# A change to a kernel

A Trainium2 kernel in raw Bass. Each change is traced through the code before it is run; then its result is given, and at the end why.

## The inputs

From the reference program:

~~~python
kernel_name = 'mk_recurrent_d1_jaxref_r4_2a51d3'
~~~

The reference program's inputs, by name, type and shape:

~~~text
L0_attn_x: float32 [8, 512, 512]
L0_attn_Wq: float32 [512, 256]
L0_attn_Wk: float32 [512, 256]
L0_attn_Wkg1: float32 [512, 16]
L0_attn_Wkg2: float32 [16, 256]
L0_attn_bkg2: float32 [256]
L0_attn_Wv: float32 [512, 512]
L0_attn_Wg: float32 [512, 512]
L0_attn_bg: float32 [512]
L0_attn_Wo: float32 [512, 512]
L0_attn_ln1_w: float32 [512]
L0_attn_ln2_w: float32 [512]
L0_attn_W1: float32 [512, 1408]
L0_attn_W3: float32 [512, 1408]
L0_attn_W2: float32 [1408, 512]
L0_ffn_U: float32 [8, 512, 64]
L0_ffn_V: float32 [8, 64, 512]
L0_ffn_W1: float32 [512, 512]
L0_ffn_b1: float32 [512]
L0_ffn_W2: float32 [512, 8]
L0_ffn_b2: float32 [8]
~~~

## The kernel

This version passes the check below. Parts that the changes do not touch are left out, as marked.

~~~python
from contextlib import ExitStack
import concourse.bass as bass
from concourse import mybir
F32 = mybir.dt.float32
F32R = mybir.dt.float32r
ALU = mybir.AluOpType
ACT = mybir.ActivationFunctionType
AX = mybir.AxisListType.X
EXP_LN_SET = "natural_log_exp_and_others"
SILU_SET = "silu_and_others"
P = 128
EPS = 1e-5
GATE_SCALE = 1.0 / 16.0
class Counts:
    def __init__(self, nc, ctx, prefix):
        self.nc, self.ctx, self.prefix, self.sems, self.per = nc, ctx, prefix, {}, {}
    def add(self, name, per=1, ctx=None):
# ... lines 18 to 20 left out
    def sem(self, name):
        return self.sems[name]
    def at(self, name, i, k=None):
        per = self.per[name]
        return self.sems[name], i * per + (per + (per if k is None else k))
# ... lines 26 to 29 left out
        for name, sem in self.sems.items():
            eng.sem_inc(sem, self.per[name])
class Regions:
    def __init__(self, counts, name, regions, order, early=()):
        self.counts, self.name, self.regions = counts, name, regions
        self.where, used = {}, [0] * len(regions)
        for n, result in enumerate(order):
            r = n % len(regions)
            used[r] += 1
            self.where[result] = (r, used[r], 1 if early and result not in early else 0)
        for r, n in enumerate(used):
            counts.add(f"{name}{r}_ready", n)
            counts.add(f"{name}{r}_taken", n)
    def region(self, result):
        return self.regions[self.where[result][0]]
    def ready_sem(self, result):
        return self.counts.sem(f"{self.name}{self.where[result][0]}_ready")
    def taken_sem(self, result):
        return self.counts.sem(f"{self.name}{self.where[result][0]}_taken")
    def value(self, what, result, i, less, before):
        r, k, bodies = self.where[result]
        name = f"{self.name}{r}_{what}"
        return self.counts.at(name, i, k - less + (bodies - before) * self.counts.per[name])
    def free(self, result, i):
        return self.value("taken", result, i, 1, 0)
    def ready(self, result, i):
        return self.value("ready", result, i, 0, 0)
    def ready_before(self, result, i):
        return self.value("ready", result, i, 0, 1)
    def taken(self, result, i):
        return self.value("taken", result, i, 0, 0)
    def taken_before(self, result, i):
        return self.value("taken", result, i, 0, 1)
def pass_over(pe, ring, results, i):
    for result in results:
        pe.wait_ge(*ring.free(result, i))
        pe.sem_inc(ring.ready_sem(result), 1)
        pe.sem_inc(ring.taken_sem(result), 1)
def bcast(ap, axis, n):
    shape = list(ap.shape)
    shape.insert(axis, n)
    return ap.unsqueeze(axis).broadcast_to(shape)
def product3(pe, out, terms, first=True, last=True):
    end = len(terms) - 1
    for n, ((lh, ll), (rh, rl)) in enumerate(terms):
        pe.matmul(out, lh, rh, start=first and n == 0, stop=False)
        pe.matmul(out, lh, rl, start=False, stop=False)
        ins = pe.matmul(out, ll, rh, start=False, stop=last and n == end)
    return ins
def loop(eng, n, first, body, peel=False):
    loop_parts(eng, n, {None: first}, lambda i, ahead: body(i, lambda: ahead(None)), peel)
def loop_parts(eng, n, parts, body, peel=False, before=None, skip=None, first=True):
    for part, work in parts.items() if first else ():
# ... lines 83 to 128 left out
def attention_weights(nc, ctx, KT, D, KD, RANK):
    def sb(name, shape, dt=F32):
        return ctx.enter_context(nc.sbuf_tensor("a_" + name, shape, dt))[:]
# ... lines 132 to 138 left out
def prepare_attention_weights(nc, ctx, pool, w, Wq, Wk, Wkg1, Wkg2, bkg2, Wv, Wg, bg, Wo, ln1_w):
# ... lines 140 to 142 left out
    def step(ins):
        steps[0] += 1
        ins.then_inc(s_step, 1)
        pool.wait_ge(s_step, steps[0])
    step(pool.memset(w["wkg2"].bitcast(F32), 0.0))
    RANK, KD = Wkg2.shape
# ... lines 149 to 159 left out
    for at in (0, 32):
        step(pool.tensor_copy(w["wkg2"][at:at + RANK, :], small))
    step(pool.tensor_tensor(w["wkg2"][64:64 + RANK, :], small, w["wkg2"][0:RANK, :].bitcast(F32), ALU.subtract))
    for n, (name, src, kt) in enumerate(jobs):
# ... lines 164 to 168 left out
        if name == "wv":
            heads = s.rearrange("p (a b) -> p a b", b=32)
            step(pool.tensor_tensor(w["fold"][:, :, 0:16], heads[:, :, 0:16], heads[:, :, 16:32], ALU.add))
            for half in (8, 4, 2, 1):
                step(pool.tensor_tensor(w["fold"][:, :, 0:half], w["fold"][:, :, 0:half],
                                        w["fold"][:, :, half:2 * half], ALU.add))
            step(pool.tensor_scalar(w["mean"], w["fold"][:, :, 0], 1.0 / 32, None, ALU.mult))
            step(pool.tensor_tensor(heads, heads, bcast(w["mean"], 2, 32), ALU.subtract))
        if name != "wo":
            step(pool.tensor_scalar(s, s, w["ln1"][:, kt:kt + 1], None, ALU.mult))
        hi, lo = (part[:, kt, 0:cols] for part in w[name])
        step(pool.tensor_copy(hi, s))
        step(pool.tensor_tensor(lo, s, hi.bitcast(F32), ALU.subtract))
def phase_f(nc, outer, background, consts, shared, x, U, V, W1, b1, W2, b2, xn_d, r1_d, gate_d):
    ident, eps = consts[0], consts[-1]
    NB, T, D = x.shape
    KT, TT = D // P, T // P
    E, R = U.shape[0], U.shape[2]
    ctx = ExitStack()
    with ctx:
        def sb(name, shape, dt=F32):
            return ctx.enter_context(nc.sbuf_tensor("f_" + name, shape, dt))[:]
        w1 = [sb(f"w1{a}", [P, KT, D], F32R) for a in ("hi", "lo")]
        vt = [sb(f"vt{a}", [P, KT, E * R], F32R) for a in ("hi", "lo")]
        ut = [sb(f"ut{a}", [P, KT, D], F32R) for a in ("hi", "lo")]
        CT = P // KT
        w2 = sb("w2", [P, KT, CT])
        partial = sb("partial", [P, T])
        b1_sb, b2_sb = sb("b1", [P, KT]), sb("b2", [P, E])
        xt = sb("xt", [P, TT, D])
        xn, u_in, gate = shared
        xn_hl = [sb(f"xn{a}", [P, KT, T], F32R) for a in ("hi", "lo")]
        h1 = sb("h1", [P, KT, T])
        assert T == E * R == KT * P == TT * P
        alpha = h1
        vx = alpha_b = gate
        vx_hl = [sb(f"vx{a}", [P, KT, T], F32R) for a in ("hi", "lo")]
        stats, mv = sb("stats", [P, TT, 6]), sb("mv", [P, TT, 2])
        rstd, r1 = sb("rstd", [P, TT]), sb("r1", [P, TT])
# ... lines 208 to 214 stand in the diff
        w1_pieces = [(w1_in[:, k, :], w1[0][:, k, :], w1[1][:, k, :]) for k in range(KT)]
# ... lines 216 to 228 stand in the diff
        def _(pool):
            background(ctx, pool)
        @block.sync
        def _(sp):
            count.credits(sp)
            def load(i):
                sp.wait_ge(*turn.ready_before(f"xn{LAST}", i))
                sp.dma_start(xt, row(x, i).rearrange("o (tt p) d -> p (o tt) d", p=P)).then_inc(count.sem("x_in"), 16)
            def weights(_):
# ... lines 238 to 241 left out
                sp.dma_start(w2[:, :, 0:E], W2.rearrange("(kt p) e -> p kt e", p=P)).then_inc(s_small, 16)
# ... lines 243 to 247 left out
            def store_xn(i):
                sp.wait_ge(*turn.taken(f"xn{LAST}", i))
                sp.dma_start(row(xn_d, i).rearrange("o p m t -> p (o m) t"), xn).then_inc(count.sem("xn_out"), 16)
# ... lines 251 to 254 left out
            def body(i, ahead):
                ahead("x")
                ahead("r1")
                ahead("xn")
            loop_parts(sp, NB, {"x": load, "weights": weights, "r1": store_r1, "xn": store_xn}, body)
# ... lines 260 to 264 left out
        def _(dve):
            def norm(i):
# ... lines 267 to 275 left out
                dve.tensor_tensor(r1, mv[:, :, 1], rstd, ALU.mult).then_inc(count.sem("m2"), 1)
                dve.wait_ge(*count.at("m2", i, 1))
                dve.tensor_tensor(r1, r1, rstd, ALU.mult).then_inc(count.sem("m2"), 1)
                for t in range(TT):
                    dve.tensor_scalar(xt[:, t, :], xt[:, t, :], mv[:, t, 0:1], rstd[:, t:t + 1],
                                                    ALU.subtract, ALU.mult).then_inc(count.sem("norm"), 1)
            def split(i):
                dve.wait_ge(*dense.ready_before(f"v{LAST}", i))
                for m in range(KT):
                    dve.wait_ge(*turn.taken(f"xn{m}", i))
                    dve.tensor_copy(xn_hl[0][:, m, :], xn[:, m, :]).then_inc(count.sem("xnhi"), 1)
                    dve.wait_ge(*count.at("xnhi", i, m + 1))
                    dve.tensor_tensor(xn_hl[1][:, m, :], xn[:, m, :],
                                                    xn_hl[0][:, m, :].bitcast(F32), ALU.subtract).then_inc(count.sem("xnlo"), 1)
            def split_weights(pieces, first):
                for n, (src, hi, lo) in enumerate(pieces, first):
                    dve.wait_ge(s_whi, n + 1)
                    dve.tensor_tensor(lo, src, hi.bitcast(F32), ALU.subtract).then_inc(s_wlo, 1)
            def zeros(_):
                dve.memset(w2, 0.0).then_inc(s_zero, 1)
            def w1_parts(_):
                split_weights(w1_pieces, 0)
            def vu_parts(_):
                split_weights(vu_pieces, KT)
# ... lines 300 to 309 stand in the diff
                dve.wait_ge(*count.at("softmax", i, 2))
                dve.tensor_tensor(logit, logit, bcast(top, 2, E), ALU.subtract).then_inc(count.sem("softmax"), 1)
                dve.wait_ge(*count.at("exp", i))
                dve.tensor_reduce(top, logit, AX, ALU.add).then_inc(count.sem("softmax"), 1)
                dve.wait_ge(*count.at("softmax", i, 4))
                dve.reciprocal(top, top).then_inc(count.sem("softmax"), 1)
                dve.wait_ge(*count.at("softmax", i, 5))
                dve.tensor_tensor(alpha.rearrange("p t (e r) -> p t e r", r=R), bcast(logit, 3, R),
                                                 bcast(bcast(top, 2, E), 3, R), ALU.mult).then_inc(count.sem("alpha"), 1)
                ahead("split")
                dve.wait_ge(*dense.ready_before(f"u{LAST}", i))
                for m in range(KT):
                    dve.wait_ge(*turn.taken(f"alpha{m}", i))
                    dve.wait_ge(*dense.ready(f"v{m}", i))
                    dve.tensor_tensor(vx[:, m, :], dense.region(f"v{m}"), alpha_b[:, m, :],
                                                          ALU.mult).then_inc(dense.taken_sem(f"v{m}"), 1)
                    dve.wait_ge(*dense.taken(f"v{m}", i))
                    dve.tensor_copy(vx_hl[0][:, m, :], vx[:, m, :]).then_inc(count.sem("vxhi"), 1)
                    dve.wait_ge(*count.at("vxhi", i, m + 1))
                    dve.tensor_tensor(vx_hl[1][:, m, :], vx[:, m, :],
                                                    vx_hl[0][:, m, :].bitcast(F32), ALU.subtract).then_inc(count.sem("vxlo"), 1)
            loop_parts(dve, NB, {"zeros": zeros, "norm": norm, "w1": w1_parts, "split": split, "vu": vu_parts}, body)
        @block.scalar
        def _(act):
            def norm(i):
                act.preload_act_table_set(EXP_LN_SET)
                act.wait_ge(*count.at("mv", i))
                act.activation(rstd, mv[:, :, 1], ACT.Ln, bias=eps).then_inc(count.sem("rstd"), 1)
                act.wait_ge(*count.at("rstd", i, 1))
                act.activation(rstd, rstd, ACT.Exp, scale=-0.5).then_inc(count.sem("rstd"), 1)
                act.wait_ge(*count.at("m2", i))
                act.activation(r1, r1, ACT.Ln, bias=eps).then_inc(count.sem("r1"), 1)
                act.wait_ge(*count.at("r1", i, 1))
                act.activation(r1, r1, ACT.Exp, scale=-0.5).then_inc(count.sem("r1"), 1)
            def fill_xn(i):
                act.wait_ge(*count.at_before("xn_out", i))
                act.wait_ge(*count.at_before("xnlo", i))
                for m in range(KT):
                    act.wait_ge(*turn.ready(f"xn{m}", i))
                    act.activation(xn[:, m, :], turn.region(f"xn{m}"), ACT.Copy).then_inc(turn.taken_sem(f"xn{m}"), 1)
            def hidden(i):
                for m in range(KT):
                    act.wait_ge(*dense.ready(f"h{m}", i))
                    act.activation(h1[:, m, :], dense.region(f"h{m}"), ACT.Relu,
                                                       bias=b1_sb[:, m:m + 1]).then_inc(dense.taken_sem(f"h{m}"), 1)
            def w1_parts(_):
                act.wait_ge(s_w1, 16)
                for src, hi, lo in w1_pieces:
                    act.activation(hi, src, ACT.Copy).then_inc(s_whi, 1)
                act.wait_ge(s_small, 48)
            def vu_parts(_):
                for n, (src, hi, lo) in enumerate(vu_pieces):
                    act.wait_ge(s_turned, n + 1)
                    act.activation(hi, src, ACT.Copy).then_inc(s_whi, 1)
            def body(i, ahead):
# ... lines 365 to 373 stand in the diff
                    act.wait_ge(*turn.ready(f"alpha{m}", i))
                    act.activation(alpha_b[:, m, :], turn.region(f"alpha{m}"), ACT.Copy).then_inc(turn.taken_sem(f"alpha{m}"), 1)
                ahead("h")
                for m in range(KT):
                    act.wait_ge(*dense.ready(f"u{m}", i))
                    act.activation(gate[:, m, :], dense.region(f"u{m}"), ACT.Silu).then_inc(dense.taken_sem(f"u{m}"), 1)
                act.wait_ge(*dense.taken(f"u{LAST}", i))
                act.dma_start(row(gate_d, i).rearrange("o p m t -> p (o m) t"), gate).then_inc(count.sem("gate_out"), 16)
            loop_parts(act, NB, {"norm": norm, "w1": w1_parts, "xn": fill_xn, "h": hidden, "vu": vu_parts},
                       body)
        @block.tensor
        def _(pe):
            def turn_weights(_):
                pe.wait_ge(*turn.taken(f"xn{LAST}", 0))
                for w, (s_in, need, src) in enumerate(((s_v, 16, v_in), (s_u, 16 * KT, u_in))):
                    pe.wait_ge(s_in, need)
                    for m in range(KT):
                        if w > 0:
                            pe.wait_ge(s_wlo, KT + m + 1)
                        for k in range(KT):
                            ins = pe.transpose(turned[m][:, k * P:(k + 1) * P], src[:, k, m * P:(m + 1) * P], ident)
                        ins.then_inc(s_turned, 1)
                pe.wait_ge(s_wlo, KT + len(vu_pieces))
            def turn_row(i):
                pe.wait_ge(*count.at("norm", i))
                for m in range(KT):
                    pe.wait_ge(*turn.free(f"xn{m}", i))
                    ps = turn.region(f"xn{m}")
                    for t in range(TT):
                        ins = pe.transpose(ps[:, t * P:(t + 1) * P], xt[:, t, m * P:(m + 1) * P], ident)
                    ins.then_inc(turn.ready_sem(f"xn{m}"), 1)
            def linear(i, name, w, src, blocks, split=None):
                for m in blocks:
                    pe.wait_ge(*dense.free(f"{name}{m}", i))
                ps = [dense.region(f"{name}{m}") for m in blocks]
                for k in range(KT):
                    if split:
                        pe.wait_ge(*count.at(split, i, k + 1))
                    for n, m in enumerate(blocks):
                        ins = product3(pe, ps[n], [(tuple(a[:, k, m * P:(m + 1) * P] for a in w),
                                                    tuple(a[:, k, :] for a in src))], first=k == 0, last=k == LAST)
                        if k == LAST:
                            ins.then_inc(dense.ready_sem(f"{name}{m}"), 1)
            def hidden(i):
                linear(i, "h", w1, xn_hl, (0,), "xnlo")
                for m in range(1, KT):
                    linear(i, "h", w1, xn_hl, (m,))
            def body(i, ahead):
                pe.wait_ge(*dense.taken(f"h{LAST}", i))
                pe.wait_ge(*dense.free("logit", i))
                ps = dense.region("logit")
                for k in range(KT):
                    ins = pe.matmul(ps[k * CT:(k + 1) * CT, :], w2[:, k, :], h1[:, k, :], start=True, stop=True,
# ... lines 427 to 439 stand in the diff
                pe.wait_ge(*count.at("alpha", i))
                for m in range(KT):
                    pe.wait_ge(*turn.free(f"alpha{m}", i))
                    ps = turn.region(f"alpha{m}")
                    for t in range(TT):
                        ins = pe.transpose(ps[:, t * P:(t + 1) * P], alpha[:, t, m * P:(m + 1) * P], ident)
                    ins.then_inc(turn.ready_sem(f"alpha{m}"), 1)
                ahead("h")
                linear(i, "u", ut, vx_hl, (0,), "vxlo")
                for m in range(1, KT):
                    linear(i, "u", ut, vx_hl, (m,))
            parts = {"xn": turn_row, "h": hidden, "vu": turn_weights}
# ... lines 452 to 460 stand in the diff
            loop_parts(pe, NB, parts, body, before=before, skip=skip)
        return count.at("gate_out", NB - 1)
def phase_a(nc, outer, consts, gate_stored, shared, w, xn_d, r1_d, xmid_d):
    ident, hmask, causal, avg32, _, ones, eps = consts
    NB, _, KT, T = xn_d.shape
    D = KT * P
    KD = w["wkg2"].shape[1]
    GR = KD // P
    NC = T // P
    KH, VH = 16, 32
# ... lines 471 to 475 left out
    with ctx:
        def sb(name, shape, dt=F32):
            return ctx.enter_context(nc.sbuf_tensor("a_" + name, shape, dt))[:]
        def pair(name, shape):
            return [sb(name + part, shape, F32R) for part in ("hi", "lo")]
        wkg1, wq, wk, wv, wg, wo = (w[name] for name in ("wkg1", "wq", "wk", "wv", "wg", "wo"))
        RANK = wkg1[0].shape[2]
        wkg2, bkg2_sb, bg_sb = w["wkg2"], w["bkg2"], w["bg"]
        xn, xa, gsilu = shared
        xa_hl = pair("xa", [P, KT, T])
        r1 = sb("r1", [P, T])
        u = sb("u", [P, T], F32R)
        shape = [P, GR * NC, P]
        k_sb, q_sb = flat(w["stage"]).rearrange("p (c t) -> p c t", t=P), sb("q", shape)
# ... lines 490 to 496 stand in the diff
        qxd = sb("qxd", [P, GR * NC * 4, 2, H32])
        a_sb = [sb(f"a{n}", [P, 2, GR, 2, P]) for n in range(2)]
        kt_sb = flat(w["fold"]).rearrange("p (g t) -> p g t", g=GR)
        state = [sb(f"state{n}", [P, GR, HG * VH]) for n in range(2)]
        sq, oc, rn = sb("sq", [P, QD, P]), sb("oc", [P, QD, P]), sb("rn", [P, QD, P])
        og_hl = pair("og", [P, KT, T])
        psum = [ctx.enter_context(nc.psum_tensor(f"a_ps{b}", [P, 512], F32))[:] for b in range(4)]
        ps_att = [ctx.enter_context(nc.psum_tensor(f"a_att{n}", [P, 2, GR, 2, P], F32))[:] for n in range(2)]
        count = Counts(nc, ctx, "a")
# ... lines 506 to 512 stand in the diff
            count.add(name, per)
        count.add("xmid_out", 16, outer)
        zs, values = [f"z{g}" for g in range(GR)], [f"v{c}" for c in range(NC)]
        gates, outs = [f"g{m}" for m in range(KT)], [f"o{m}" for m in range(KT)]
        assert GR == 2 and NC == 4
        order = [(None, ["kt0"]), ("k0", ["k0"]), (None, ["ds0", "kt1"]), ("k1", ["k1"]),
                 (None, ["ds1", "var0", "kt2"]), ("q0", ["q0"]), ("q1", ["q1"]), (None, ["ds2", "var1"]),
                 ("u", ["u"]), (None, ["var2"]), ("z", zs), ("v0", values[:1]),
                 (None, ["var3"]), ("v1", values[1:]), ("g", gates),
                 (None, outs), ("body", [])]
        early = {part: results for part, results in order if part}
        late = {order[n + 1][0]: results for n, (part, results) in enumerate(order) if not part}
        dense = Regions(count, "dense", psum[0:3], sum((results for _, results in order), []), sum(early.values(), []))
        att = Regions(count, "att", ps_att, [f"{c}_{n}" for c in range(NC) for n in range(2)])
        mix = Regions(count, "mix", psum[3:4], list(range(NC)))
        LAST = KT - 1
        s_next = ctx.enter_context(nc.semaphore("a_next"))
        parity, s_parity = sb("parity", [P, 2]), ctx.enter_context(nc.semaphore("a_parity"))
# ... lines 531 to 534 left out
        def _(sp):
# ... lines 536 to 542 left out
            def body(i, ahead):
                ahead("xa")
                sp.wait_ge(*count.at_before("xmid_out", i))
                sp.dma_start(xn, row(xn_d, i).rearrange("o p m t -> p (o m) t")).then_inc(count.sem("xn_in"), 16)
# ... lines 547 to 551 left out
            loop_parts(sp, NB, {"xa": load}, body, skip=next_phase, first=False)
            sp.wait_ge(s_next, 16)
        @block.vector
        def _(dve):
            def split(i):
                for m in range(KT):
                    dve.wait_ge(*count.at("xahi", i, m + 1))
                    dve.tensor_tensor(xa_hl[1][:, m, :], xa[:, m, :],
                                                    xa_hl[0][:, m, :].bitcast(F32), ALU.subtract).then_inc(count.sem("xalo"), 1)
            def inner_gate(i):
                dve.wait_ge(*dense.ready("u", i))
# ... lines 563 to 566 left out
                dve.tensor_tensor(u[32:32 + RANK], ps, u[0:RANK].bitcast(F32), ALU.subtract).then_inc(dense.taken_sem("u"), 1)
            def sum_gates(i):
                def group(buf, g):
                    return flat(buf[:, g * NC:(g + 1) * NC, :])
                for g in range(GR):
                    dve.wait_ge(*count.at("absz", i, g + 1))
                    dve.wait_ge(*dense.ready(f"z{g}", i))
                    dve.tensor_scalar(group(neg, g), dense.region(f"z{g}"),
                                                          bkg2_sb[:, g:g + 1], 0.0, ALU.add, ALU.min).then_inc(dense.taken_sem(f"z{g}"), 1)
                for g in range(GR):
                    dve.wait_ge(*dense.taken(f"z{g}", i))
                    dve.wait_ge(*count.at("softz", i, g + 1))
                    dve.tensor_tensor(group(neg, g), group(neg, g), group(soft, g), ALU.subtract).then_inc(count.sem("logg"), 1)
                    dve.wait_ge(*count.at("logg", i, g + 1))
                    for gc in range(g * NC, (g + 1) * NC):
                        dve.tensor_tensor_scan(cum[:, gc, :], ones, neg[:, gc, :], 0.0, ALU.mult,
                                                            ALU.add).then_inc(count.sem("cum"), 1)
                dve.wait_ge(*count.at("cum", i))
                for dst, n, ref in ((lv64, P, H64 - 1), (lv32, H64, H32 - 1), (dq, H32, H32 // 2 - 1)):
                    cv = flat(cum).rearrange("p (b t) -> p b t", t=n)
                    dv = flat(dst).rearrange("p (b t) -> p b t", t=n)
                    at = cv[:, :, ref]
                    dve.tensor_tensor(dv, cv, bcast(at, 2, n), ALU.subtract).then_inc(count.sem("offs"), 1)
            def weigh_upper(i):
                dve.wait_ge(*dense.taken(f"q{GR - 1}", i))
                for name, buf, n, spread in (("64", lv64, P, qx64), ("32", lv32, H64, qx32)):
                    def halves(ap, part):
                        return flat(ap).rearrange("p (b a t) -> p b a t", a=2, t=n // 2)[:, :, part, :]
                    dve.wait_ge(*count.at("e" + name, i, 1))
                    dve.tensor_tensor(halves(buf, 0), halves(buf, 0), halves(k_sb, 0),
                                      ALU.mult).then_inc(count.sem("m" + name), 1)
                    dve.wait_ge(*count.at("e" + name, i, 2))
                    for odd in range(2):
                        dve.scalar_tensor_tensor(spread[:, :, odd, :], halves(buf, 1), parity[:, odd:odd + 1],
                                                 halves(q_sb, 1), ALU.mult, ALU.mult).then_inc(count.sem("m" + name), 1)
            def weigh_last(i):
                dve.wait_ge(*count.at("edk", i))
                dve.tensor_tensor(dk, dk, k_sb, ALU.mult).then_inc(count.sem("mdk"), 1)
                dve.wait_ge(*count.at("edq", i))
                def blocks(ap):
                    return flat(ap).rearrange("p (b t) -> p b t", t=H32)
# ... lines 608 to 613 stand in the diff
                dve.tensor_tensor(parity, parity, hmask[:, 4:6], ALU.add).then_inc(s_parity, 1)
                dve.wait_ge(s_parity, 2)
                dve.tensor_tensor(parity, parity, hmask[:, 6:8], ALU.add).then_inc(s_parity, 1)
                dve.wait_ge(s_parity, 3)
                dve.memset(u.bitcast(F32), 0.0)
                for ps in ps_att:
                    for strip in range(2):
                        dve.memset(ps[:, strip], 0.0)
            def body(i, ahead):
                ahead("split")
                for c in range(NC):
                    if c > 0:
                        dve.wait_ge(*mix.ready(c - 1, i))
                    for n in range(2):
                        dve.wait_ge(*att.ready(f"{c}_{n}", i))
                        ps = att.region(f"{c}_{n}").rearrange("p s g o t -> p (s g o) t")
                        dve.tensor_tensor(a_sb[n].rearrange("p s g o t -> p (s g o) t"), ps, bcast(causal, 1, 4 * GR),
                                          ALU.mult).then_inc(att.taken_sem(f"{c}_{n}"), 1)
                    if c + 1 < NC:
                        new, old = state[(c + 1) % 2], state[c % 2]
                        dve.wait_ge(*dense.ready(f"ds{c}", i))
                        ds = dense.region(f"ds{c}")[:, 0:GR * 2 * VH].rearrange("p (g o v) -> p g o v", g=GR, v=VH)
                        for g in range(GR):
                            ins = dve.tensor_tensor(new[:, g, :].rearrange("p (h o v) -> p h o v", o=2, v=VH),
                                                    bcast(ds[:, g], 1, HG // 2),
                                                    bcast(hmask.rearrange("p (h o) -> p h o", o=2), 3, VH), ALU.mult)
                            if g == 0:
                                ins.then_inc(count.sem("first"), 1)
                        ins.then_inc(dense.taken_sem(f"ds{c}"), 1)
                        if c > 0:
                            dve.wait_ge(*count.at("first", i, c + 1))
                            dve.wait_ge(*dense.taken(f"ds{c}", i))
                            dve.wait_ge(*count.at("decay", i))
                            for g in range(GR):
                                gc = g * NC + c
                                dve.scalar_tensor_tensor(new[:, g, :], old[:, g, :],
                                                                        decay[:, gc:gc + 1], new[:, g, :],
                                                                        ALU.mult, ALU.add).then_inc(count.sem("state"), 1)
                            dve.wait_ge(*count.at("state", i, GR * c))
                    else:
                        ahead("u")
                    if c > 0:
                        gated(i, c - 1)
                ahead("gates")
# ... lines 658 to 663 stand in the diff
                    dve.tensor_tensor(xn[:, m, :], dense.region(f"o{m}"), xn[:, m, :],
                                                          ALU.add).then_inc(dense.taken_sem(f"o{m}"), 1)
            def gated(i, c):
                dve.wait_ge(*count.at("rn", i, c + 1))
                dve.tensor_tensor(rn, rn, oc, ALU.mult).then_inc(count.sem("og"), 1)
                dve.wait_ge(*dense.taken(f"g{LAST}", i))
                dve.wait_ge(*count.at("og", i, 2 * c + 1))
                dve.tensor_tensor(rn, rn, gsilu[:, :, tokens(c)], ALU.mult).then_inc(count.sem("og"), 1)
                dve.wait_ge(*count.at("og", i, 2 * c + 2))
                dve.tensor_copy(og_hl[0][:, :, tokens(c)], rn).then_inc(count.sem("oghi"), 1)
                dve.wait_ge(*count.at("oghi", i, c + 1))
# ... lines 675 to 681 stand in the diff
                pool.wait_ge(*count.at("xa_in", i))
# ... lines 683 to 695 stand in the diff
        def _(act):
            def half(buf, n, part):
                return flat(buf).rearrange("p (b a t) -> p b a t", a=2, t=n // 2)[:, :, part, :]
            def split(i):
                act.wait_ge(*dense.ready_before(f"g{LAST}", i))
                for m in range(KT):
                    act.wait_ge(*count.at("xa", i, m + 1))
                    act.activation(xa_hl[0][:, m, :], xa[:, m, :], ACT.Copy).then_inc(count.sem("xahi"), 1)
            def fill(name, buf, g, scale):
                def part(i):
                    act.wait_ge(*dense.ready(f"{name}{g}", i))
                    act.activation(flat(buf[:, g * NC:(g + 1) * NC, :]),
                                                            dense.region(f"{name}{g}"), ACT.Copy, scale=scale).then_inc(dense.taken_sem(f"{name}{g}"), 1)
                return part
            def soft_gates(i):
                def group(g):
                    return flat(soft[:, g * NC:(g + 1) * NC, :])
                for g in range(GR):
                    act.wait_ge(*dense.ready(f"z{g}", i))
                    ps = dense.region(f"z{g}")
                    act.activation(group(g), ps, ACT.Abs, bias=bkg2_sb[:, g:g + 1]).then_inc(count.sem("absz"), 1)
                for g in range(GR):
                    act.wait_ge(*count.at("absz", i, g + 1))
                    act.activation(group(g), group(g), ACT.Exp, scale=-1.0).then_inc(count.sem("expz"), 1)
                    act.wait_ge(*count.at("expz", i, g + 1))
                    act.activation(group(g), group(g), ACT.Ln, bias=1.0).then_inc(count.sem("softz"), 1)
            def value(i, c):
                act.wait_ge(*dense.ready(f"v{c}", i))
                act.activation(v_tok[:, c, :], dense.region(f"v{c}"), ACT.Copy).then_inc(dense.taken_sem(f"v{c}"), 1)
            def exponentials(i):
                for n, (name, buf, length) in enumerate((("e64", lv64, P), ("e32", lv32, H64))):
                    act.wait_ge(*count.at("offs", i, n + 1))
                    for part, sign in ((0, -1), (1, 1)):
                        b = half(buf, length, part)
                        act.activation(b, b, ACT.Exp, scale=sign * GATE_SCALE).then_inc(count.sem(name), 1)
                    if n > 0:
                        value(i, n)
                act.wait_ge(*count.at("offs", i, 3))
                act.activation(dk, dq, ACT.Exp, scale=-GATE_SCALE).then_inc(count.sem("edk"), 1)
# ... lines 735 to 743 stand in the diff
                act.preload_act_table_set(SILU_SET)
                if isinstance(i, int) and i == 0:
                    act.wait_ge(*gate_stored)
                act.wait_ge(*count.at_before("oglo", i))
                for m in range(KT):
                    act.wait_ge(*dense.ready(f"g{m}", i))
                    act.activation(gsilu[:, m, :], dense.region(f"g{m}"), ACT.Silu,
                                                       bias=bg_sb[:, m:m + 1]).then_inc(dense.taken_sem(f"g{m}"), 1)
                act.preload_act_table_set(EXP_LN_SET)
            def body(i, ahead):
                ahead("split")
                for c in range(NC):
                    if c + 1 < NC:
                        act.wait_ge(*dense.ready(f"kt{c}", i))
                        act.activation(flat(kt_sb), dense.region(f"kt{c}")[:, 0:GR * P],
                                                            ACT.Copy).then_inc(dense.taken_sem(f"kt{c}"), 1)
                    for part in (("k0",), ("k1",), ("q0", "q1"), ())[c]:
                        ahead(part)
                    if c > 0:
                        inverse_deviation(i, c - 1)
                    act.wait_ge(*mix.ready(c, i))
# ... lines 765 to 768 left out
                    act.activation(flat(oc), ps, ACT.Copy).then_inc(mix.taken_sem(c), 1)
                ahead("z")
                ahead("v0")
                inverse_deviation(i, NC - 1)
                ahead("exponentials")
                ahead("g")
                act.wait_ge(*dense.taken(f"o{LAST}", i))
                act.dma_start(row(xmid_d, i).rearrange("o p m t -> p (o m) t"), xn).then_inc(count.sem("xmid_out"), 16)
            def inverse_deviation(i, c):
                act.wait_ge(*dense.ready(f"var{c}", i))
# ... lines 779 to 781 left out
                act.activation(flat(rn), ps, ACT.Ln, bias=eps).then_inc(dense.taken_sem(f"var{c}"), 1)
                act.wait_ge(*dense.taken(f"var{c}", i))
                act.activation(rn, rn, ACT.Exp, scale=-0.5).then_inc(count.sem("rn"), 1)
            parts = {"split": split}
            for name, buf, scale in (("k", k_sb, VH ** -0.5), ("q", q_sb, 1.0)):
                for g in range(GR):
                    parts[f"{name}{g}"] = fill(name, buf, g, scale)
# ... lines 789 to 792 left out
        def _(pe):
            def linear(i, name, w, src, m):
                pe.wait_ge(*dense.free(f"{name}{m}", i))
                ps = dense.region(f"{name}{m}")
                product3(pe, ps, [
                    (tuple(a[:, k, m * P:(m + 1) * P] for a in w), tuple(a[:, k, :] for a in src)) for k in range(KT)]).then_inc(dense.ready_sem(f"{name}{m}"), 1)
            def weights(i, c):
                for n in range(2):
                    pe.wait_ge(*att.free(f"{c}_{n}", i))
# ... lines 802 to 812 left out
                for g in range(GR):
                    gc = g * NC + c
                    q64, q32, qd = qx64[:, gc], qx32[:, 2 * gc:2 * gc + 2], qxd[:, 4 * gc:4 * gc + 4]
                    for s, at, keys, q in ((0, H64, lv64, q64), (H32, H64, lv64, q64), (H64, H64 + H32, lv32, q32[:, 1]),
# ... lines 817 to 819 left out
                        for strip in range(4):
                            ins = block_product(strip, g, s, at, keys, q)
                            if g == GR - 1 and (s, at) == (0, 0) and strip == 1:
                                ins.then_inc(att.ready_sem(f"{c}_0"), 1)
                ins.then_inc(att.ready_sem(f"{c}_1"), 1)
            def variance(i, c):
                pe.wait_ge(*count.at("sq", i, c + 1))
                pe.wait_ge(*dense.free(f"var{c}", i))
                ps = dense.region(f"var{c}")
                pe.matmul(ps, avg32, flat(sq), start=True, stop=True).then_inc(dense.ready_sem(f"var{c}"), 1)
            def keys(i):
                pe.wait_ge(*dense.free("k0", i))
                ps = dense.region("k0")
                for k in range(KT):
                    pe.wait_ge(*count.at("xalo", i, k + 1))
                    ins = product3(pe, ps, [(tuple(a[:, k, 0:P] for a in wk), tuple(a[:, k, :] for a in xa_hl))],
                                   first=k == 0, last=k == LAST)
                ins.then_inc(dense.ready_sem("k0"), 1)
            def inner_gate(i):
                pe.wait_ge(*dense.free("u", i))
# ... lines 840 to 857 left out
            def body(i, ahead):
                weights(i, 0)
                for c in range(NC):
                    gcs = [g * NC + c for g in range(GR)]
                    if c + 1 < NC:
# ... lines 863 to 865 left out
                        for g in range(GR):
                            ins = pe.transpose(ps[:, g * P:(g + 1) * P], khat[:, gcs[g], :], ident)
# ... lines 868 to 874 left out
                        for g in range(GR):
                            for strip in range(4):
                                n, at = 2 * VH, H32 * strip
                                h = g * HG + 2 * strip
                                ins = pe.matmul(ps[at:at + H32, g * n:(g + 1) * n], kt_sb[:, g, at:at + H32],
# ... lines 880 to 901 left out
                    for h in range(QD * HQ):
                        quad, j = h // HQ, h % HQ
                        strip, odd = h % HG // 2, h % 2
                        ins = pe.matmul(ps[VH * j:VH * (j + 1), quad, :], v_tok[:, c, VH * h:VH * (h + 1)],
# ... lines 906 to 923 left out
def phase_m(nc, consts, xmid_stored, shared, x, xmid_d, gate_d, W1, W3, W2, ln2_w, out):
    ident, avg_all, eps = consts[0], consts[4], consts[-1]
    NB, _, KT, T = xmid_d.shape
    D, F = W1.shape
    FT = F // P
    TT = T // P
# ... lines 930 to 932 left out
    with ctx:
        def sb(name, shape, dt=F32):
            return ctx.enter_context(nc.sbuf_tensor("m_" + name, shape, dt))[:]
# ... lines 936 to 948 left out
        psum = [ctx.enter_context(nc.psum_tensor(f"m_ps{b}", [P, 512], F32))[:] for b in range(8)]
        count = Counts(nc, ctx, "m")
# ... lines 951 to 957 left out
        turned = [f"t{t}" for t in range(TT)]
        dense = Regions(count, "dense", psum[1:4], late + early, early)
# ... lines 960 to 974 left out
        def _(sp):
# ... lines 976 to 986 left out
            def body(i, ahead):
# ... lines 988 to 1005 left out
        def _(dve):
            def weights(j):
                if j >= FT:
                    return
                for n in range(3 * j, 3 * j + 3):
                    _, scale, hi, lo = jobs[n]
# ... lines 1012 to 1015 left out
                for n in range(3 * j, 3 * j + 3):
                    _, scale, hi, lo = jobs[n]
                    dve.wait_ge(s_whi, n + 1)
                    dve.tensor_tensor(lo, stage[n % STAGES], hi.bitcast(F32), ALU.subtract).then_inc(s_wlo, 1)
            def scale(i):
# ... lines 1021 to 1039 left out
            def body(i, ahead):
# ... lines 1041 to 1073 left out
        def _(act):
            def weights(j):
                if j >= FT:
                    return
                for n in range(3 * j, 3 * j + 3):
                    _, scale, hi, _ = jobs[n]
# ... lines 1080 to 1117 left out
            def body(i, ahead):
# ... lines 1119 to 1149 left out
        def _(pe):
# ... lines 1151 to 1155 left out
            def up(i, j, parts=(0, 1)):
                for n in parts:
# ... lines 1158 to 1161 left out
                    for k in range(KT):
# ... lines 1163 to 1168 left out
                        ins = pe.matmul(ps, wl, xh, start=False, stop=k == KT - 1)
                    ins.then_inc(dense.ready_sem(f"{ab}{j}"), 1)
            def down(i, j):
# ... lines 1172 to 1174 left out
                for m in range(KT):
# ... lines 1176 to 1182 left out
                    ins = pe.matmul(ps, ll, rh, start=False, stop=j == FT - 1)
# ... lines 1184 to 1187 left out
            def turn(i, t):
                pe.wait_ge(*acc.free(f"t{t}", i))
                ps = acc.region(f"t{t}")
                for m in range(KT):
                    pe.wait_ge(*count.at("y", i, m + 1))
                    ins = pe.transpose(ps[:, m * P:(m + 1) * P], gate[:, m, t * P:(t + 1) * P], ident)
                ins.then_inc(acc.ready_sem(f"t{t}"), 1)
            def body(i, ahead):
# ... lines 1196 to 1222 left out
def build(nc, x, Wq, Wk, Wkg1, Wkg2, bkg2, Wv, Wg, bg, Wo, ln1_w, ln2_w, W1, W3, W2, U, V, fW1, fb1, fW2, fb2, out):
    NB, T, D = x.shape
    KT = D // P
# ... lines 1226 to 1229 left out
    with ExitStack() as ctx:
# ... lines 1231 to 1234 left out
        shared = [ctx.enter_context(nc.sbuf_tensor(n, [P, KT, T], F32))[:] for n in ("row0", "row1", "row2")]
# ... lines 1236 to 1257 left out
~~~

## The check

Each version is built for the chip and then run in the instruction-level simulator with its race detector on. The run must end, and the outputs must be finite and agree with the reference within bounds. A version can fail by a data race, a semaphore race, a deadlock, NaN or inf, wrong values, a read of memory that it has not written, or a refusal by the build. The simulator fills memory that was never written with NaN and refuses most reads of bytes that still belong to an earlier tile.

## Change 1, to the kernel above

~~~diff
--- before.py
+++ after.py
@@ -208,7 +208,7 @@
         logit, top = sb("logit", [P, TT, E]), sb("top", [P, TT])
         psum = [ctx.enter_context(nc.psum_tensor(f"f_ps{b}", [P, 512], F32))[:] for b in range(8)]
         w1_in, v_in = h1, gate
-        turned = psum[0:4]
+        turned = [psum[n] for n in (0, 1, 2, 7)]
         s_w1, s_v, s_u, s_small, s_turned, s_whi, s_wlo, s_next, s_zero = (
             ctx.enter_context(nc.semaphore(f"fw_{n}"))
             for n in ("w1", "v", "u", "small", "turned", "hi", "lo", "next", "zero"))
@@ -216,13 +216,13 @@
         vu_pieces = [(turned[m], w[0][:, m, :], w[1][:, m, :]) for w in (vt, ut) for m in range(KT)]
         count = Counts(nc, ctx, "f")
         for name, per in (("stats", TT), ("mv", TT), ("rstd", 2), ("m2", 2), ("r1", 2), ("norm", TT),
-                          ("xnhi", KT), ("xnlo", KT), ("softmax", 5), ("exp", 1), ("alpha", 1), ("vxhi", KT),
+                          ("xnhi", KT), ("xnlo", KT), ("softmax", 5), ("exp", 1), ("partial", 1), ("alpha", 1), ("vxhi", KT),
                           ("vxlo", KT), ("x_in", 16), ("xn_out", 16), ("r1_out", 16)):
             count.add(name, per)
         count.add("gate_out", 16, outer)
         xn_parts, alphas, hs, vs, us = ([f"{n}{m}" for m in range(KT)] for n in ("xn", "alpha", "h", "v", "u"))
-        turn = Regions(count, "turn", psum[0:3], xn_parts + alphas, xn_parts)
-        dense = Regions(count, "dense", psum[3:8], ["logit"] + vs[:1] + ["turned"] + vs[1:] + hs + us, hs)
+        turn = Regions(count, "turn", psum[0:3], xn_parts + ["turned"] + alphas, xn_parts)
+        dense = Regions(count, "dense", psum[3:8], ["logit"] + vs + hs + us, hs)
         LAST = KT - 1
         block = ctx.enter_context(nc.Block())
         @block.gpsimd
@@ -300,10 +300,10 @@
                 dve.wait_ge(s_small, 48)
             def body(i, ahead):
                 ahead("norm")
-                dve.wait_ge(*dense.ready("turned", i))
-                slices = dense.region("turned").rearrange("p (t k e) -> p t e k", k=KT, e=CT)[:, :, 0:E, :]
-                dve.tensor_reduce(logit, slices, AX, ALU.add).then_inc(dense.taken_sem("turned"), 1)
-                dve.wait_ge(*dense.taken("turned", i))
+                dve.wait_ge(*turn.ready("turned", i))
+                slices = turn.region("turned").rearrange("p (t k e) -> p t e k", k=KT, e=CT)[:, :, 0:E, :]
+                dve.tensor_reduce(logit, slices, AX, ALU.add).then_inc(turn.taken_sem("turned"), 1)
+                dve.wait_ge(*turn.taken("turned", i))
                 dve.tensor_tensor(logit, logit, bcast(b2_sb, 1, TT), ALU.add).then_inc(count.sem("softmax"), 1)
                 dve.wait_ge(*count.at("softmax", i, 1))
                 dve.tensor_reduce(top, logit, AX, ALU.max).then_inc(count.sem("softmax"), 1)
@@ -365,9 +365,9 @@
                 ahead("norm")
                 act.wait_ge(*dense.ready("logit", i))
                 act.activation(partial, dense.region("logit"), ACT.Copy).then_inc(dense.taken_sem("logit"), 1)
+                ahead("xn")
                 act.wait_ge(*count.at("softmax", i, 3))
                 act.activation(logit, logit, ACT.Exp).then_inc(count.sem("exp"), 1)
-                ahead("xn")
                 act.preload_act_table_set(SILU_SET)
                 act.wait_ge(*count.at_before("gate_out", i))
                 for m in range(KT):
@@ -427,13 +427,13 @@
                                     tile_position=(0, k * CT))
                 ins.then_inc(dense.ready_sem("logit"), 1)
                 for m in range(KT):
-                    if m == 1:
+                    if m == 2:
                         pe.wait_ge(*dense.taken("logit", i))
-                        pe.wait_ge(*dense.free("turned", i))
-                        ps = dense.region("turned")
+                        pe.wait_ge(*turn.free("turned", i))
+                        ps = turn.region("turned")
                         for t in range(TT):
                             ins = pe.transpose(ps[:, t * P:(t + 1) * P], partial[:, t * P:(t + 1) * P], ident)
-                        ins.then_inc(dense.ready_sem("turned"), 1)
+                        ins.then_inc(turn.ready_sem("turned"), 1)
                     linear(i, "v", vt, xn_hl, (m,))
                     if m == 1:
                         ahead("xn")
@@ -452,9 +452,9 @@
             def before(part):
                 if part == "h":
                     pe.wait_ge(s_wlo, KT)
-                    pass_over(pe, turn, alphas, -1)
+                    pass_over(pe, turn, ["turned"] + alphas, -1)
                 if part in ("h", "body"):
-                    pass_over(pe, dense, {"h": ["logit"] + vs[:1] + ["turned"] + vs[1:], "body": us}[part], -1)
+                    pass_over(pe, dense, {"h": ["logit"] + vs, "body": us}[part], -1)
             def skip(part):
                 slots, results = {"xn": (turn, xn_parts), "h": (dense, hs)}[part]
                 pass_over(pe, slots, results, NB)
@@ -490,7 +490,7 @@
         neg, soft, cum = sb("neg", shape), sb("soft", shape), sb("cum", shape)
         lv64, lv32, dq, dk = sb("lv64", shape), sb("lv32", shape), sb("dq", shape), sb("dk", shape)
         khat, qhat = soft, neg
-        decay = sb("decay", [P, GR * NC])
+        decay, last = sb("decay", [P, GR * NC]), sb("last", [P, GR * NC])
         v_tok = sb("v_tok", [P, NC, D])
         qx64 = sb("qx64", [P, GR * NC, 2, H64])
         qx32 = sb("qx32", [P, GR * NC * 2, 2, H32])
@@ -506,7 +506,7 @@
         for name, per in (("xa_in", 32), ("xn_in", 16), ("xa", KT), ("xahi", KT), ("xalo", KT), ("uhi", 2),
                           ("absz", GR),
                           ("expz", GR), ("softz", GR), ("logg", GR), ("cum", GR * NC), ("offs", 3),
-                          ("offk", 1), ("e64", 2), ("e32", 2), ("edk", 1), ("edq", 1), ("ekh", 1), ("eqh", 1),
+                          ("bias", 1), ("e64", 2), ("e32", 2), ("edk", 1), ("edq", 1), ("ekh", 1), ("eqh", 1),
                           ("decay", 1), ("m64", 3), ("m32", 3), ("mdk", 1), ("mdq", 2), ("mkh", 1), ("mqh", 1),
                           ("state", GR * (NC - 2)), ("first", NC - 1), ("weighing", NC),
                           ("sq", NC), ("rn", NC), ("og", 2 * NC), ("oghi", NC), ("oglo", NC)):
@@ -608,6 +608,11 @@
                 for odd in range(2):
                     dve.scalar_tensor_tensor(qxd[:, :, odd, :], blocks(dq), parity[:, odd:odd + 1], blocks(q_sb),
                                              ALU.mult, ALU.mult).then_inc(count.sem("mdq"), 1)
+            def weigh_decayed(i):
+                dve.wait_ge(*count.at("ekh", i))
+                dve.tensor_tensor(khat, khat, k_sb, ALU.mult).then_inc(count.sem("mkh"), 1)
+                dve.wait_ge(*count.at("eqh", i))
+                dve.tensor_tensor(qhat, qhat, q_sb, ALU.mult).then_inc(count.sem("mqh"), 1)
             def clear(_):
                 dve.tensor_tensor(parity, hmask[:, 0:2], hmask[:, 2:4], ALU.add).then_inc(s_parity, 1)
                 dve.wait_ge(s_parity, 1)
@@ -658,6 +663,7 @@
                 gated(i, NC - 1)
                 ahead("upper")
                 ahead("last")
+                ahead("decayed")
                 dve.wait_ge(*count.at("xn_in", i))
                 for m in range(KT):
                     dve.wait_ge(*dense.ready(f"o{m}", i))
@@ -675,7 +681,7 @@
                 dve.tensor_tensor(og_hl[1][:, :, tokens(c)], rn,
                                                 og_hl[0][:, :, tokens(c)].bitcast(F32), ALU.subtract).then_inc(count.sem("oglo"), 1)
             loop_parts(dve, NB, {"clear": clear, "split": split, "u": inner_gate, "gates": sum_gates,
-                                 "upper": weigh_upper, "last": weigh_last}, body)
+                                 "upper": weigh_upper, "last": weigh_last, "decayed": weigh_decayed}, body)
         @block.gpsimd
         def _(pool):
             def scale(i):
@@ -683,13 +689,6 @@
                 for m in range(KT):
                     pool.tensor_tensor(xa[:, m, :], xa[:, m, :], r1, ALU.mult).then_inc(count.sem("xa"), 1)
             def body(i, ahead):
-                pool.wait_ge(*count.at("cum", i))
-                pool.tensor_tensor(khat, cum, bcast(cum[:, :, P - 1], 2, P), ALU.subtract).then_inc(count.sem("offk"), 1)
-                pool.wait_ge(*dense.taken(f"q{GR - 1}", i))
-                pool.wait_ge(*count.at("ekh", i))
-                pool.tensor_tensor(khat, khat, k_sb, ALU.mult).then_inc(count.sem("mkh"), 1)
-                pool.wait_ge(*count.at("eqh", i))
-                pool.tensor_tensor(qhat, qhat, q_sb, ALU.mult).then_inc(count.sem("mqh"), 1)
                 ahead("scale")
             loop_parts(pool, NB, {"scale": scale}, body)
         @block.scalar
@@ -735,9 +734,13 @@
                 act.wait_ge(*count.at("edk", i))
                 act.activation(dq, dq, ACT.Exp, scale=GATE_SCALE).then_inc(count.sem("edq"), 1)
                 value(i, 2)
-                act.wait_ge(*count.at("offk", i))
-                act.activation(khat, khat, ACT.Exp, scale=-GATE_SCALE).then_inc(count.sem("ekh"), 1)
                 value(i, 3)
+                act.activation(last, cum[:, :, P - 1], ACT.Copy, scale=GATE_SCALE).then_inc(count.sem("bias"), 1)
+                act.wait_ge(*count.at("bias", i))
+                for gc in range(GR * NC):
+                    ins = act.activation(khat[:, gc, :], cum[:, gc, :], ACT.Exp, scale=-GATE_SCALE,
+                                         bias=last[:, gc:gc + 1])
+                ins.then_inc(count.sem("ekh"), 1)
                 act.activation(qhat, cum, ACT.Exp, scale=GATE_SCALE).then_inc(count.sem("eqh"), 1)
                 act.activation(decay, cum[:, :, P - 1], ACT.Exp, scale=GATE_SCALE).then_inc(count.sem("decay"), 1)
             def output_gate(i):
~~~

### Trace

1. Hunks in order.
 - Phase f, `turned`: weight-transpose banks go from psum 0-3 to 0, 1, 2, 7.
 - Count `partial` added. The result "turned" moves from `dense` (psum 3-7) to `turn` (psum 0-2).
 - DVE: the wait, read and release of "turned" go through `turn`.
 - ACT: `ahead("xn")` moves ahead of the softmax wait and Exp.
 - PE: the transposes of `partial` move from m == 1 to m == 2, into the `turn` region.
 - PE `before`: the pass-over lists follow the new orders.
 - Phase a: buffer `last` [P, 8]; count `offk` becomes `bias`.
 - DVE: new part `weigh_decayed`, called after "last". Pool: the khat/qhat work is removed.
 - ACT: khat comes from eight Exp instructions with a per-partition bias; `value(i, 3)` moves earlier.

2. Does bank 7 collide with early work? The asserts and four 128-wide pieces give KT = TT = 4. The new dense order has 13 results over 5 regions: logit r0, v0-v3 r1-r4, h0-h3 r0-r3, u0 r4, u1-u3 r0-r2. Before the first body, `hidden(0)` uses r0-r3, which are banks 3, 4, 5, 6. Bank 7 is r4, whose early users v3(-1) and u0(-1) are only passed over. In the old order, h took 4-7 and left 3 free. Banks 0-2 are guarded by `pe.wait_ge(*turn.taken(f"xn{LAST}", 0))`, and ACT releases xn0..xn3 in FIFO order. The final `pe.wait_ge(s_wlo, KT + len(vu_pieces))` precedes any body use. The bank choice follows the new order.

3. Do the `turn` counts hold? The order xn0-3, turned, alpha0-3 gives r0: xn0, xn3, alpha1; r1: xn1, turned, alpha2; r2: xn2, alpha0, alpha3; three each. For r1, credit is 3; xn1(0) makes 4; pass-over of turned and alpha2 makes 6; xn1(1) makes 7; turned(0) makes 8. `ready("turned", 0)` is 0*3 + 3 + (2 + 3) = 8. For a middle row i = 2 it is 14, and one more per use in between gives the same. For the last row, `skip` passes xn(NB) over in the same place, before turned(NB-1). PE issues xn(i+1) at the end of m == 1, turned(i) at m == 2, then alphas: the ring's order.

4. Dense counts: r0 credit 3, logit(-1) passed 4, h0(0) 5; `ready("h0", 0)` is 3 + 2 = 5. For r4 (per 2): credit 2, v3(-1) 3, u0(-1) 4, v3(0) 5; `ready("v3", 0)` is 2 + 1 + 2 = 5. The pass lists `["logit"] + vs` and `us` match.

5. Can phase f lock? PE at m == 2 needs xn1(i+1) taken, to reuse r1. ACT takes it in `ahead("xn")`, now before the wait on softmax 3. DVE reaches softmax 3 only after turned, so the old ACT order would have closed a cycle; the move opens it. `fill_xn(i+1)` waits on xn_out and xnlo of row i, both done independently of turned(i). xn3 reuses r0 after xn0, released by the same ACT loop. alpha2 needs turned taken, from DVE's reduce. h1 needs v0 taken, which DVE does after alpha0 is taken; ACT copies alphas before `ahead("h")`. No cycle shows.

6. Is `partial` overwritten too early? ACT writes row i+1 after logit(i+1) is ready, a PE increment issued after the transposes of row i. The Trainium skill's TensorE page has matmuls completing in program order, and a PE transpose is one. DVE's reduction reads PSUM bank 1 after ready, and PE rewrites it only after taken. The count `partial` only receives its credit and has no waiter.

7. Phase a, ACT arithmetic. `last` is GATE_SCALE*cum[127], and khat is exp(-GATE_SCALE*cum + last). The removed Pool path gave exp(-GATE_SCALE*(cum - cum[127])): equal apart from rounding. `last` is written under its own name, and `act.wait_ge(*count.at("bias", i))` stands before the first bias read. A [P,1] SBUF bias is legal for ScalarE. `cum` is complete: DVE waits for all of `cum` before the third `offs`, which ACT has already awaited.

8. khat is `soft`. Could ACT overwrite soft while DVE reads it for logg? DVE waits on logg, then cum, then increments offs; ACT waits offs 3 first. Previous PE reads of khat precede the earlier Exp writes to soft under the same z ordering. cum(i+1) is written only after softz(i+1), which ACT issues after exponentials(i).

9. Does a single increment cover eight khat writes? Only gc = 7 carries `ekh`; gc 0..6 carry none, and DVE reads all eight after `ekh`. The Trainium skill's TensorE page calls ACT strict FIFO with no reordering, and its PSUM page says an engine-attached update fires on completion. It does not say in so many words that one ACT completion implies all earlier writes landed. The printed code points both ways: DVE's state loop increments `first` separately for g = 0, while `clear` memsets ps_att with no increment, leaving a later DVE update as the visible ordering to PE. Issue in FIFO with a later completion makes seven escaped writes unlikely, yet this remains the residual risk.

10. DVE `weigh_decayed`: k_sb and q_sb are complete because `weigh_upper` has waited on `q1` taken, and ACT fills k before q. mkh and mqh keep one increment per row. Both operands are in SBUF, starting at partition 0: legal. PE's waits on mkh/mqh are in lines left out; the names and totals are unchanged.

11. Deadlock in phase a? DVE after "last" waits ekh and eqh. ACT before those needs v1-v3. In the dense order z0, z1, v0, var3, v1, v2, v3 over three banks, v1 follows z1 (DVE has taken it in gates), v2 follows v0, v3 follows var3: all released earlier. ACT then goes to "g". Outputs o wait for DVE after decayed, but nothing in exponentials waits for o. `value(i, 3)` sooner needs no Pool result.

12. Pool loses waits on cum, q1 taken, ekh and eqh. What remains, `scale`, still waits `xa_in`; khat and qhat no longer belong to Pool. Whether the load of xa waits for split is in omitted lines, but scale follows the load either way. `last` adds 32 bytes per partition.

13. The two halves hold together: the ring orders match PE issue, and the ACT reorder prevents the one cycle. The riskiest new access is DVE's read of khat blocks 0-6 under one `ekh`, closed by ACT's FIFO and `ins.then_inc(count.sem("ekh"), 1)`. A pass is the likelier forecast; failing that, a data race there.

Verdict before the run: it passes the check (chance of passing: 73 in 100).

### Result

The version passed the check. It also gave the right result on a Trainium2 chip.

## Why change 1 passed

A near version deadlocked:

~~~text
DeadlockException: Deadlock detected!
simulate(): machine quiescent with 16 timeline(s) still parked — deadlock:
  Core 0: DVE waits for PE, PE waits for ACT, ACT waits for DVE.
  The program has branches, so an instruction said to be still to come may never run.
  Core 0: DVE is stuck at I-550 (TensorReduce, kernel.py:305): f_turn1_ready (Sem130) is 7 and must be >= 8. PE I-1106 (Matmult, kernel.py:403) adds 1 on each pass of its loop, and PE is stuck in that loop at I-1115; 5 more instructions would add to it.
  Core 0: PE is stuck at I-1115 (Matmult, kernel.py:403): f_turn0_taken (Sem129) is 6 and must be >= 7. ACT I-800 (Activation,
~~~

From that version to this one:

~~~diff
--- before.py
+++ after.py
@@ -366,7 +366,7 @@
                 act.wait_ge(*dense.ready("logit", i))
                 act.activation(partial, dense.region("logit"), ACT.Copy).then_inc(dense.taken_sem("logit"), 1)
+                ahead("xn")
                 act.wait_ge(*count.at("softmax", i, 3))
                 act.activation(logit, logit, ACT.Exp).then_inc(count.sem("exp"), 1)
-                ahead("xn")
                 act.preload_act_table_set(SILU_SET)
                 act.wait_ge(*count.at_before("gate_out", i))
~~~

The place most easily broken is the cycle between PE, ACT and DVE in phase f. `turned` shares the `turn` ring with xn0 to xn3. In PE's body, `ahead("xn")` at `m == 1` issues the next row's transposes, and the `partial` transposes follow at `m == 2`. xn0 and xn3 share region 0, so PE stops at xn3 until ACT has taken xn0.

In the near version ACT first executes `act.wait_ge(*count.at("softmax", i, 3))`. DVE reaches that increment only after reducing `turned`, which PE has not issued.

The message's numbers fit the first body. `turn.free("xn3", 1)` is 1*3 + 3 + 1 = 7, while `f_turn0_taken` stands at 6: credit 3, xn0 and xn3 of row 0, and the passed-over alpha1. `f_turn1_ready` is 7, after xn1 of row 1, and DVE needs 0*3 + 3 + 5 = 8 for `turned`.

The passing version places `ahead("xn")` before the softmax wait. ACT then takes xn0 to xn3, PE proceeds to `turned`, and DVE can reach softmax 3. The deciding rule comes from the code, and the message confirms it: a queue that waits in program order must release what the awaited party needs first.

The trace in hindsight. Step 5 decided it: it states that the old ACT order would have closed a cycle and that the move opens it. It names the xn1 reuse at `m == 2`; the message shows PE stopping earlier, at region 0, most likely for xn3, which needs xn0 taken. Step 3's values 7 and 8 for region 1 match the message. 

Step 8's claim about PE's earlier reads of khat and step 10's waits on mkh and mqh rest on left-out lines. Step 9 left open whether one `ekh` covers eight writes. The race detector accepted it, and the chip run gave the right result; the chip run is one outcome, not a proof for every timing.

To carry over. When a result moves into a ring shared with results issued ahead for the next row, walk each engine's program order and check that the consumer releasing the ring does not first wait on something that depends on the moved result.
